# A change to a kernel

A Trainium2 kernel in raw Bass. Each change is traced through the code before it is run; then its result is given, and at the end why.

## The inputs

From the reference program:

~~~python
kernel_name = 'mk_xattn_ffn_d1_seqx_r4_9cdcb7'
~~~

The reference program's inputs, by name, type and shape:

~~~text
x: float32 [16, 128, 1024]
ctx_4096: float32 [16, 128, 1024]
L0_ffn_gate_codes: int32 [2752, 1024]
L0_ffn_gate_scales: float32 [2752, 16]
L0_ffn_up_codes: int32 [2752, 1024]
L0_ffn_up_scales: float32 [2752, 16]
L0_ffn_down_codes: int32 [1024, 2752]
L0_ffn_down_scales: float32 [1024, 43]
~~~

## The kernel

This version passes the check below. Parts that the changes do not touch are left out, as marked.

~~~python
from contextlib import ExitStack
import concourse.bass as bass
from concourse import mybir
F32 = mybir.dt.float32
F32R = mybir.dt.float32r
I32 = mybir.dt.int32
BF16 = mybir.dt.bfloat16
ALU = mybir.AluOpType
ACT = mybir.ActivationFunctionType
AX = mybir.AxisListType
P = 128
HEADS = 8
BLOCK = 64
EPS = 1e-5
WIDE = 512
XS = 2
LR = 4
LINES = [(0.30380716919898987, 1.1266502141952515), (0.1301555633544922, 0.12570476531982422),
         (0.09966795146465302, 0.014562471769750118), (0.09105003625154495, 0.0),
         (0.08134990185499191, -0.0017696022987365723), (0.09180294722318649, -0.02929653413593769),
         (0.12190717458724976, -0.16882604360580444), (0.2770431637763977, -1.2163453102111816)]
CENTRE = 7.0
class Turn:
    def __init__(self, p, k):
        self.n = p * XS + k
        self.slot = k % XS
        self.round = p + k // XS
class Steps:
    def __init__(self, sem):
        self.sem, self.base, self.local = sem, 0, 0
    def mark(self, ins):
        ins.then_inc(self.sem, 1)
        self.local += 1
        return self.base + self.local
    def enter(self, p, per, first=0):
        start = self.base + self.local - first * per
        self.base, self.local, self.start, self.per = p * per + start, 0, start, per
    def leave(self, end):
        assert self.local == self.per, (self.local, self.per)
        self.base, self.local = self.start + end * self.per, 0
def wait(eng, sem, value):
    if not (isinstance(value, int) and value <= 0):
        eng.wait_ge(sem, value)
def xattn_ffn(nc, x, ctx, gu_codes, gu_scales, d_codes, d_scales, out):
    B, C, N = x.shape
    T = B * C
    GU = gu_codes.shape[0]
    KT = d_codes.shape[0]
    HT = N // P
    TB = T // WIDE
    TT = T // P
    HALF = P // 2
    QT = WIDE // P
    FULL = KT - 1
    ITEM = HT * P
    assert C == P and ITEM == N and GU == 2 * FULL + 1 and N == 2 * WIDE and T == TB * WIDE
    assert B % XS == 0 and FULL % 2 == 1 and TB == 4
    NI = GU + KT
    x1_dram = nc.dram_tensor("x1_scratch", (B, P, N), F32).ap()
    wd_dram = nc.dram_tensor("wd_scratch", (KT, P, N), F32).ap()
    inter_dram = nc.dram_tensor("inter_scratch", (TT, P, KT, P), F32).ap()
    with ExitStack() as st:
        def sb(name, shape, dt):
            return st.enter_context(nc.sbuf_tensor(name, shape, dt))
        def sem(name):
            return st.enter_context(nc.semaphore(name))
        R1 = sb("R1", [P, 2 * HT * T], F32R)
        R2 = sb("R2", [P, 8 * ITEM], F32R)
        F = sb("F", [P, 15 * N], F32)
        ident = sb("ident", [P, P], F32)
        headmask = sb("headmask", [P, P], F32)
# ... lines 72 to 74 left out
        bn = sb("bn", [P, 2, 6], F32)
        bn2 = sb("bn2", [P, 2, 6], F32)
        mv = sb("mv", [P, 2], F32)
        mv2 = sb("mv2", [P, 2], F32)
        veps = sb("veps", [P, 1], F32)
        veps2 = sb("veps2", [P, 1], F32)
        rstd = sb("rstd", [P, 1], F32)
        rstd2 = sb("rstd2", [P, 1], F32)
        nmr = sb("nmr", [P, 1], F32)
        nmr2 = sb("nmr2", [P, 1], F32)
        nkmax = sb("nkmax", [P, 1], F32)
        ksum = sb("ksum", [P, 1], F32)
        rksum = sb("rksum", [P, 1], F32)
        rden = sb("rden", [P, HT * HEADS], F32)
        kvs = sb("kvs", [P, P], F32)
        banks = [st.enter_context(nc.psum_tensor(f"bank{i}", [P, 2, WIDE], F32)) for i in range(4)]
        xh = R1[:, 0:HT * T].rearrange("p (t n) -> p t n", t=HT)
        xl = R1[:, HT * T:2 * HT * T].rearrange("p (t n) -> p t n", t=HT)
        wgu = R2[:, :].rearrange("p (s q g n) -> p s q g n", s=2, q=2, g=2)
        def f(i, n=1):
            return F[:, i * N:(i + n) * N]
# ... lines 96 to 100 left out
        w = [f(11), f(12)]
        silu = [F[:, 13 * N + s * WIDE:13 * N + (s + 1) * WIDE] for s in range(2)]
        inter = [F[:, 14 * N + s * WIDE:14 * N + (s + 1) * WIDE] for s in range(2)]
        xs, cs = [f(13), f(0)], [f(14), f(1)]
        x1 = [f(2), f(3)]
        expq = [f(4), f(11)]
        expk, expkT, ctxT, softq, x2, rdenw = [f(5 + i) for i in range(6)]
        pT1, pT2, pT3 = [banks[i][:, :, :].rearrange("p a n -> p (a n)") for i in range(3)]
        pDen = banks[3][:, 0, 0:HT * HEADS]
        pKV = banks[3][:, 1, 0:P]
        HW = KT * WIDE
        IT = KT * P
# ... lines 113 to 116 left out
        FS = 15
# ... lines 118 to 125 left out
        GROUPS = [(0, 4), (4, 8), (8, 12), (12, FS), (FS, KT)]
        consts_ready = sem("consts_ready")
        x_in = [sem(f"x_in{s}") for s in range(XS)]
        ctx_in = [sem(f"ctx_in{s}") for s in range(XS)]
        x1_stored = [sem(f"x1_stored{s}") for s in range(XS)]
        veps_ready, rstd_ready, nmr_ready = sem("veps_ready"), sem("rstd_ready"), sem("nmr_ready")
        veps2_ready, rstd2_ready, nmr2_ready = sem("veps2_ready"), sem("rstd2_ready"), sem("nmr2_ready")
        kmax_ready, expq_ready, expk_ready = sem("kmax_ready"), sem("expq_ready"), sem("expk_ready")
        ctx_turned, ctxT_ready = sem("ctx_turned"), sem("ctxT_ready")
        expk_turned, expkT_ready = sem("expk_turned"), sem("expkT_ready")
        den_done, rden_ready, rdenw_ready = sem("den_done"), sem("rden_ready"), sem("rdenw_ready")
        rksum_ready, rden_turned = sem("rksum_ready"), sem("rden_turned")
        kv_done, kvs_ready, softq_ready = sem("kv_done"), sem("kvs_ready"), sem("softq_ready")
        attn_done, x1_ready, x2_ready = sem("attn_done"), sem("x1_ready"), sem("x2_ready")
        x2_turned, xh_ready, xl_ready = sem("x2_turned"), sem("xh_ready"), sem("xl_ready")
# ... lines 141 to 160 left out
        NCONST = 3
        LOOPS = B // XS - 1
        PAIRS = FULL // 2
        TILES = 2 * TT
        def stages(p, k):
            i = p * XS + k
            if not isinstance(i, int):
                return Turn(p, k), Turn(p, k - 1), Turn(p, k - 2)
            return [Turn(p, k - d) if 0 <= i - d < B else None for d in range(3)]
        def tokens_of(v, t):
            return v[:, :, t.n * P:(t.n + 1) * P] if isinstance(t.n, int) else v[:, :, bass.ds(t.n * P, P)]
        block = st.enter_context(nc.Block())
        @block.sync
        def _(sp):
            def load_codes(n, slot, src):
                sp.dma_start(codes[slot], src).then_inc(codes_in[slot], 16)
            def load_scales(n, slot, src):
                sp.dma_start(scales[slot], src.unsqueeze(1).to_broadcast([2, BLOCK, ITEM])).then_inc(scales_in[slot], 16)
            def at(a, i):
                return a[i] if isinstance(i, int) else a[bass.ds(i, 1)].rearrange("o p n -> (o p) n")
            def load_item(n, slot, cod, scl, i):
                wait(sp, code7_ready, n - 1)
                load_codes(n, slot, at(cod, i))
                wait(sp, w_ready, n - 1)
                load_scales(n, slot, at(scl, i))
            def load_x(t):
                sp.dma_start(xs[t.slot], at(x, t.n)).then_inc(x_in[t.slot], 16)
            def load_ctx(t):
                sp.dma_start(cs[t.slot], at(ctx, t.n)).then_inc(ctx_in[t.slot], 16)
            load_item(0, 0, gu_codes, gu_scales, 0)
            load_item(1, 1, gu_codes, gu_scales, 1)
            load_x(Turn(0, 0))
            load_ctx(Turn(0, 0))
            sp.wait_ge(wl_ready, 2)
            load_x(Turn(0, 1))
            load_ctx(Turn(0, 1))
            def mixer_turn(p, k, load):
                b, new = Turn(p, k - 1), Turn(p, k + 1)
                if stages(p, k)[2]:
                    c = Turn(p, k - 2)
                    sp.wait_ge(x1_stored[c.slot], (c.round + 1) * 16)
                if load:
                    sp.wait_ge(ctx_turned, b.n + 1)
                    sp.wait_ge(expk_ready, b.n + 1)
                    load_ctx(new)
                sp.wait_ge(x1_ready, b.n + 1)
                if load:
                    load_x(new)
                sp.dma_start(at(x1_dram, b.n), x1[b.slot]).then_inc(x1_stored[b.slot], 16)
            mixer_turn(0, 1, True)
            with sp.Fori(0, LOOPS - 1) as p:
                for k in range(2, 2 + XS):
                    mixer_turn(p, k, True)
            for k in range(2, 2 + XS + 1):
                mixer_turn(LOOPS - 1, k, k == 2)
            sp.wait_ge(xl_ready, B)
            for s in range(XS):
                sp.wait_ge(x1_stored[s], B // XS * 16)
            load_item(2, 0, d_codes, d_scales, 0)
            load_item(3, 1, gu_codes, gu_scales, 2)
            def store_block(c, tb, rows=None):
                s = tb % 2
                sp.wait_ge(blocks_done, c * TB + tb + 1 + TB)
                if rows is None:
                    dst = inter_dram[tb * QT:(tb + 1) * QT, :, bass.ds(c, 1), :].rearrange("q p o n -> p (q o) n")
                    sp.dma_start(dst, inter[s].rearrange("p (q n) -> p q n", q=QT)).then_inc(inter_stored[s], 16)
                    return
                for a in range(2):
                    dst = inter_dram[tb * QT:(tb + 1) * QT, a * HALF:(a + 1) * HALF, c, :].rearrange("q p n -> p q n")
                    sp.dma_start(dst, inter[s][0:HALF, :].rearrange("p (q n) -> p q n", q=QT)).then_inc(inter_stored[s], 16)
            def store_wd(c, par):
                sp.wait_ge(w_ready, c * 3 + 3)
                sp.dma_start(at(wd_dram, c), w[par]).then_inc(wd_stored[par], 16)
            with sp.Fori(0, PAIRS) as p:
                for j in range(2):
# ... lines 236 to 256 left out
            def load_stage(half, g):
                a, b = GROUPS[g]
                src = wd_dram[a:b, :, half * WIDE:(half + 1) * WIDE].rearrange("k p n -> p k n")
                if a < FS:
                    dst = F[:, a * WIDE:b * WIDE].rearrange("p (k n) -> p k n", n=WIDE)
                else:
                    dst = R2[:, IT:IT + (b - a) * WIDE].bitcast(F32).rearrange("p (k n) -> p k n", n=WIDE)
                sp.dma_start(dst, src).then_inc(stage_in[g], 16)
            def load_tile(t, slot, half, cols=(0, KT)):
                g = t + half * TT
                wait(sp, il_ready, g - 1)
                a, b = cols
                dst = it[slot][:, a * P:b * P].rearrange("p (k n) -> p k n", n=P)
                src = inter_dram[t] if isinstance(t, int) else \
                    inter_dram[bass.ds(t, 1)].rearrange("o p k n -> (o p) k n")
                sp.dma_start(dst, src[:, a:b, :]).then_inc(inter_in[slot], 16)
# ... lines 273 to 286 left out
            def load_x1(t, slot, half):
                sp.dma_start(xo[slot], at(x1_dram, t)[:, half * WIDE:(half + 1) * WIDE]).then_inc(x1_in[slot], 16)
            def store_y(t, slot, half):
                sp.wait_ge(y_ready, t + half * TT + 1)
                sp.dma_start(at(out, t)[:, half * WIDE:(half + 1) * WIDE], yo[slot]).then_inc(y_stored[slot], 16)
# ... lines 292 to 313 left out
        def _(pool):
            own = Steps(pool_step)
            m = [own.mark(nc.gpsimd.memset(a, v)) for a, v in
                 ((ident[:, :], 0.0), (headmask[:, :], 1.0), (headsel[:, :], 1.0), (halfneg[:, :], -0.5), (one[:, :], 1.0))]
            pool.wait_ge(pool_step, m[-1])
            nc.gpsimd.affine_select(out=ident[:, :], in_=ident[:, :], compare_op=ALU.not_equal, fill=1.0, base=0,
                                    pattern=[[-1, P]], channel_multiplier=1).then_inc(consts_ready, 1)
            D = P // HEADS
            for a, cols in ((headmask[:, :].rearrange("p (h d) -> p h d", h=HEADS), D), (headsel[:, :].unsqueeze(2), 1)):
                k = own.mark(nc.gpsimd.affine_select(out=a, in_=a, compare_op=ALU.is_ge, fill=0.0, base=0,
                                                     pattern=[[-D, HEADS], [0, cols]], channel_multiplier=1))
                pool.wait_ge(pool_step, k)
                nc.gpsimd.affine_select(out=a, in_=a, compare_op=ALU.is_ge, fill=0.0, base=D - 1,
                                        pattern=[[D, HEADS], [0, cols]], channel_multiplier=-1).then_inc(consts_ready, 1)
            def power(src_ready, n, dst, src, ready):
                pool.wait_ge(src_ready, n + 1)
                nc.gpsimd.tensor_tensor(dst, src, halfneg[:, :], ALU.pow).then_inc(ready, 1)
            def mixer_turn(p, k):
                a, b, _ = stages(p, k)
                if a:
                    power(veps_ready, a.n, rstd[:, :], veps[:, :], rstd_ready)
                if b:
                    power(veps2_ready, b.n, rstd2[:, :], veps2[:, :], rstd2_ready)
                if a:
                    pool.wait_ge(rden_ready, a.n + 1)
                    wait(pool, rden_turned, a.n)
                    nc.gpsimd.tensor_tensor(rdenw.rearrange("p (t d) -> p t d", d=D),
                                            rden[:, :].unsqueeze(2).to_broadcast([P, HT * HEADS, D]),
                                            one[:, :].unsqueeze(2).to_broadcast([P, HT * HEADS, D]),
                                            ALU.mult).then_inc(rdenw_ready, 1)
            mixer_turn(0, 0)
            mixer_turn(0, 1)
            with pool.Fori(0, LOOPS) as p:
                for k in range(2, 2 + XS):
                    mixer_turn(p, k)
            mixer_turn(LOOPS, 2)
            mixer_turn(LOOPS, 3)
        def lines_of(act, n, s, middle=None):
            act.wait_ge(code7_ready, n + 1)
            for q in range(8):
                if q < LR:
                    wait(act, lines_merged, (n - 1) * 6 + [4, 4, 5, 6][q])
                else:
                    act.wait_ge(lines_merged, n * 6 + [1, 1, 2, 3][q - LR])
                slope, offset = LINES[q]
                nc.scalar.activation(lines[q % LR], code7[s], ACT.Copy, bias=offset, scale=slope).then_inc(line_ready, 1)
                if q == LR - 1 and middle:
                    middle()
        @block.scalar
        def _(act):
            def hi_of(n, s, c, g, par):
                act.wait_ge(w_ready, n + 1)
                wait(act, up_done, (c - 1) * TB)
                nc.scalar.activation(wgu[:, par, 0, g], w[s], ACT.Copy).then_inc(wh_ready, 1)
            def mixer_turn(p, k):
                a, b, c = stages(p, k)
                if a:
                    act.wait_ge(nmr_ready, a.n + 1)
                    if c:
                        act.wait_ge(softq_ready, c.n + 1)
                    nc.scalar.activation(expq[a.slot], xs[a.slot], ACT.Exp, bias=nmr[:, :], scale=rstd[:, :]).then_inc(expq_ready, 1)
                    act.wait_ge(kmax_ready, a.n + 1)
                    wait(act, expk_turned, a.n)
                    wait(act, rksum_ready, a.n)
                    nc.scalar.activation(expk, cs[a.slot], ACT.Exp, bias=nkmax[:, :], accum_out=ksum[:, :]).then_inc(expk_ready, 1)
                if c:
                    act.wait_ge(x2_turned, c.n + 1)
                    nc.scalar.copy(tokens_of(xh, c), pT2.rearrange("p (t n) -> p t n", t=HT)).then_inc(xh_ready, 1)
                if a:
                    act.wait_ge(ctx_turned, a.n + 1)
                    wait(act, kv_done, a.n)
                    nc.scalar.copy(ctxT, pT2).then_inc(ctxT_ready, 1)
                    act.wait_ge(expk_turned, a.n + 1)
                    nc.scalar.copy(expkT, pT1).then_inc(expkT_ready, 1)
                if b:
                    act.wait_ge(nmr2_ready, b.n + 1)
                    if c:
                        act.wait_ge(x2_turned, c.n + 1)
                    nc.scalar.activation(x2, x1[b.slot], ACT.Identity, bias=nmr2[:, :], scale=rstd2[:, :]).then_inc(x2_ready, 1)
            lines_of(act, 0, 0)
            hi_of(0, 0, 0, 0, 0)
            lines_of(act, 1, 1)
            hi_of(1, 1, 0, 1, 0)
            mixer_turn(0, 0)
            mixer_turn(0, 1)
            with act.Fori(0, LOOPS) as p:
                for k in range(2, 2 + XS):
                    mixer_turn(p, k)
            mixer_turn(LOOPS, 2)
            mixer_turn(LOOPS, 3)
            def silu_of(c, tb):
                act.wait_ge(gate_done, c * TB + tb + 1)
                act.wait_ge(blocks_done, c * TB + tb - 1 + TB)
                nc.scalar.activation(silu[tb % 2], banks[tb][:, 0, :], ACT.Silu).then_inc(silu_ready, 1)
            def chunk_pair(p):
                for j in range(2):
                    c = p * 2 + j
                    n = p * 6 + 2 + 3 * j
                    lines_of(act, n, j)
                    silu_of(c, 0)
                    lines_of(act, n + 1, 1 - j)
                    silu_of(c, 1)
                    lines_of(act, n + 2, j, lambda: hi_of(n + 1, 1 - j, c + 1, 0, 1 - j))
                    hi_of(n + 2, j, c + 1, 1, 1 - j)
                    silu_of(c, 2)
                    silu_of(c, 3)
# ... lines 420 to 438 left out
            def split_weights(half):
                for g, (a, b) in enumerate(GROUPS):
                    act.wait_ge(stage_in[g], 16 * (half + 1))
                    for k in range(a, b):
                        if half:
                            act.wait_ge(down_step, KT * (TT - 1) + k + 1)
                        nc.scalar.copy(wdh[:, k, :], stage[k]).then_inc(wdh_ready, 1)
            def split_tile(g, slot, uses):
                act.wait_ge(inter_in[slot], uses)
                wait(act, down_step, (g - 1) * KT)
                nc.scalar.copy(ih[slot], it[slot]).then_inc(ih_ready, 1)
# ... lines 450 to 454 left out
            act.wait_ge(last_in[0], 16)
            nc.scalar.copy(ih[0][:, FULL * P:], it[0][:, FULL * P:]).then_inc(ih_ready, 1)
            act.wait_ge(last_in[1], 16)
            split_tile(1, 1, 16)
# ... lines 459 to 468 left out
        def _(dve):
            own = Steps(dve_step)
            def after(token):
                dve.wait_ge(dve_step, token)
            for i in range(TB):
                nc.vector.memset(bn[:, 0, i:i + 1], 0.0).then_inc(blocks_done, 1)
            def centre(n, s):
                dve.wait_ge(codes_in[s], centre_round(n))
                nc.vector.tensor_scalar(code7[s], codes[s], CENTRE, None, ALU.subtract).then_inc(code7_ready, 1)
            def centre_round(n):
                return 16 * (n // 2 + 1)
            def merge(n, s, round_, middle=None, w_free=None):
                at = lambda q: lines[q % LR]
                vt = nc.vector
                dve.wait_ge(line_ready, n * 8 + 2)
                vt.scalar_tensor_tensor(low, at(0), 0.0, at(1), ALU.min, ALU.min).then_inc(lines_merged, 1)
                for q in (2, 3):
                    dve.wait_ge(line_ready, n * 8 + q + 1)
                    dve.wait_ge(lines_merged, n * 6 + q - 1)
                    vt.tensor_tensor(low, low, at(q), ALU.min).then_inc(lines_merged, 1)
                if middle:
                    middle()
                dve.wait_ge(line_ready, n * 8 + 6)
                vt.tensor_tensor(high, at(4), at(5), ALU.max).then_inc(lines_merged, 1)
                for q in (6, 7):
                    dve.wait_ge(line_ready, n * 8 + q + 1)
# ... lines 495 to 500 left out
                dve.wait_ge(scales_in[s], round_)
                vt.tensor_tensor(w[s], w[s], scales[s], ALU.mult).then_inc(w_ready, 1)
            def lo_of(m, s, g, par):
                dve.wait_ge(wh_ready, m + 1)
                nc.vector.tensor_tensor(wgu[:, par, 1, g], w[s], wgu[:, par, 0, g].bitcast(F32), ALU.subtract).then_inc(wl_ready, 1)
            for n in range(2):
                centre(n, n)
                merge(n, n, 16)
                dve.wait_ge(w_ready, n + 1)
                lo_of(n, n, n, 0)
            def stats(src, bn_, mv_, veps_, ready):
                for i in range(2):
                    nc.vector.bn_stats(bn_[:, i, :], src[:, i * WIDE:(i + 1) * WIDE])
                dve.drain()
                after(own.mark(nc.vector.bn_aggr(mv_[:, :], bn_[:, :, :].rearrange("p a n -> p (a n)"))))
                nc.vector.tensor_scalar(veps_[:, :], mv_[:, 1:2], EPS, None, ALU.add).then_inc(ready, 1)
            def mixer_turn(p, k):
                a, b, c = stages(p, k)
                if a:
                    dve.wait_ge(x_in[a.slot], (a.round + 1) * 16)
                    stats(xs[a.slot], bn, mv, veps, veps_ready)
                    dve.wait_ge(ctx_in[a.slot], (a.round + 1) * 16)
                    nc.vector.tensor_reduce(nkmax[:, :], cs[a.slot], AX.X, ALU.max, negate=True).then_inc(kmax_ready, 1)
                    dve.wait_ge(rstd_ready, a.n + 1)
                    nc.vector.scalar_tensor_tensor(nmr[:, :], mv[:, 0:1], -1.0, rstd[:, :], ALU.mult, ALU.mult).then_inc(nmr_ready, 1)
                if b:
                    dve.wait_ge(kv_done, b.n + 1)
                    dve.wait_ge(rksum_ready, b.n + 1)
                    nc.vector.scalar_tensor_tensor(kvs[:, :], pKV, rksum[:, :], headmask[:, :], ALU.mult, ALU.mult).then_inc(kvs_ready, 1)
                if b:
                    dve.wait_ge(rden_turned, b.n + 1)
                    nc.vector.tensor_tensor(softq, expq[b.slot], pT3, ALU.mult).then_inc(softq_ready, 1)
                if c:
                    dve.wait_ge(xh_ready, c.n + 1)
                    h, l = (tokens_of(v, c) for v in (xh, xl))
                    nc.vector.tensor_tensor(l, pT2.rearrange("p (t n) -> p t n", t=HT), h.bitcast(F32), ALU.subtract).then_inc(xl_ready, 1)
                if b:
                    dve.wait_ge(attn_done, b.n + 1)
                    if not a:
                        dve.wait_ge(x1_stored[b.slot], b.round * 16)
                    nc.vector.tensor_tensor(x1[b.slot], xs[b.slot], pT1, ALU.add).then_inc(x1_ready, 1)
                    dve.wait_ge(x1_ready, b.n + 1)
                    stats(x1[b.slot], bn2, mv2, veps2, veps2_ready)
                if a:
                    dve.wait_ge(den_done, a.n + 1)
                    nc.vector.reciprocal(rden[:, :], pDen).then_inc(rden_ready, 1)
                    dve.wait_ge(expk_ready, a.n + 1)
                    nc.vector.reciprocal(rksum[:, :], ksum[:, :]).then_inc(rksum_ready, 1)
                if b:
                    dve.wait_ge(rstd2_ready, b.n + 1)
                    nc.vector.scalar_tensor_tensor(nmr2[:, :], mv2[:, 0:1], -1.0, rstd2[:, :], ALU.mult, ALU.mult).then_inc(nmr2_ready, 1)
            dve.wait_ge(consts_ready, NCONST)
            mixer_turn(0, 0)
            mixer_turn(0, 1)
            with dve.Fori(0, LOOPS) as p:
                own.enter(p, XS * 2)
                for k in range(2, 2 + XS):
                    mixer_turn(p, k)
            own.leave(LOOPS)
            mixer_turn(LOOPS, 2)
            mixer_turn(LOOPS, 3)
            def block_out(c, tb):
                dve.wait_ge(silu_ready, c * TB + tb + 1)
                dve.wait_ge(up_done, c * TB + tb + 1)
                wait(dve, inter_stored[tb % 2], c * 32 + 16 * (tb // 2))
                nc.vector.tensor_tensor(inter[tb % 2], silu[tb % 2], banks[tb][:, 1, :], ALU.mult).then_inc(blocks_done, 1)
            centre(2, 0)
            def chunk_pair(p):
                for j in range(2):
                    c = p * 2 + j
                    n = p * 6 + 2 + 3 * j
                    def centre_in(k, s):
                        dve.wait_ge(codes_in[s], p * 48 + 16 * (k // 2 + 1))
                        nc.vector.tensor_scalar(code7[s], codes[s], CENTRE, None, ALU.subtract).then_inc(code7_ready, 1)
                    def round_in(k):
                        return p * 48 + 16 * (k // 2 + 1)
# ... lines 577 to 581 left out
                    def middle():
                        dve.wait_ge(w_ready, n + 2)
                        lo_of(c * 2 + 2, 1 - j, 0, 1 - j)
                        centre_in(k + 3, 1 - j)
# ... lines 586 to 596 left out
            def centre_last(n, s):
                dve.wait_ge(codes_in[s], 16 * (n // 2 + 1))
                nc.vector.tensor_scalar(code7[s], codes[s], CENTRE, None, ALU.subtract).then_inc(code7_ready, 1)
# ... lines 600 to 613 left out
            def split_weights(half):
                for k in range(KT):
                    dve.wait_ge(wdh_ready, half * KT + k + 1)
                    nc.vector.tensor_tensor(wdl[:, k, :], stage[k], wdh[:, k, :].bitcast(F32), ALU.subtract).then_inc(wdl_ready, 1)
            def lo_full(slot):
                h = ih[slot].bitcast(F32)
                return nc.vector.tensor_tensor(il[slot][:, 0:FULL * P], it[slot][:, 0:FULL * P], h[:, 0:FULL * P], ALU.subtract)
            def lo_last(slot):
                h = ih[slot].bitcast(F32)
                nc.vector.tensor_tensor(ih[slot][HALF:P, FULL * P:], it[slot][HALF:P, FULL * P:], h[HALF:P, FULL * P:],
                                        ALU.subtract).then_inc(il_ready, 1)
            def split_tile(g, slot):
                dve.wait_ge(ih_ready, g + 1)
                lo_full(slot)
                lo_last(slot)
            def tile_out(g, slot, uses):
                dve.wait_ge(down_step, (g + 1) * KT)
                dve.wait_ge(x1_in[slot], uses)
                wait(dve, y_stored[slot], uses - 16)
                nc.vector.tensor_tensor(yo[slot], xo[slot], banks[slot][:, 0, :], ALU.add).then_inc(y_ready, 1)
# ... lines 634 to 660 left out
        def _(pe):
            def turn_tiles(dst, src):
                for t in range(HT):
                    i = pe.transpose(dst[:, t * P:(t + 1) * P], src[:, t * P:(t + 1) * P], ident[:, :])
                return i
            def mixer_turn(p, k):
                a, b, c = stages(p, k)
                if b:
                    pe.wait_ge(ctxT_ready, b.n + 1)
                    pe.wait_ge(expkT_ready, b.n + 1)
                    for t in range(HT):
                        i = pe.matmul(pKV, expkT[:, t * P:(t + 1) * P], ctxT[:, t * P:(t + 1) * P],
                                      start=(t == 0), stop=(t == HT - 1))
                    i.then_inc(kv_done, 1)
                    pe.wait_ge(rdenw_ready, b.n + 1)
                    turn_tiles(pT3, rdenw).then_inc(rden_turned, 1)
                if c:
                    pe.wait_ge(x2_ready, c.n + 1)
                    pe.wait_ge(ctxT_ready, min(c.n + 2, B) if isinstance(c.n, int) else c.n + 2)
                    turn_tiles(pT2, x2).then_inc(x2_turned, 1)
                if a:
                    pe.wait_ge(expq_ready, a.n + 1)
                    wait(pe, rden_ready, a.n)
                    for t in range(HT):
                        i = pe.matmul(pDen[:, t * HEADS:(t + 1) * HEADS], expq[a.slot][:, t * P:(t + 1) * P], headsel[:, :],
                                      start=True, stop=True)
                    i.then_inc(den_done, 1)
                if b:
                    pe.wait_ge(kvs_ready, b.n + 1)
                    pe.wait_ge(softq_ready, b.n + 1)
                    for h in range(2):
                        i = pe.matmul(pT1[:, h * WIDE:(h + 1) * WIDE], kvs[:, :], softq[:, h * WIDE:(h + 1) * WIDE],
                                      start=True, stop=True)
                    i.then_inc(attn_done, 1)
                if a:
                    pe.wait_ge(ctx_in[a.slot], (a.round + 1) * 16)
                    if c:
                        pe.wait_ge(xl_ready, c.n + 1)
                    turn_tiles(pT2, cs[a.slot]).then_inc(ctx_turned, 1)
                    pe.wait_ge(expk_ready, a.n + 1)
                    if b:
                        pe.wait_ge(x1_ready, b.n + 1)
                    turn_tiles(pT1, expk).then_inc(expk_turned, 1)
            pe.wait_ge(consts_ready, NCONST)
            mixer_turn(0, 0)
            mixer_turn(0, 1)
            with pe.Fori(0, LOOPS) as p:
                for k in range(2, 2 + XS):
                    mixer_turn(p, k)
            mixer_turn(LOOPS, 2)
            mixer_turn(LOOPS, 3)
            def products(dst, par, g, tb):
                for t in range(HT):
                    hi, lo = (wgu[:, par, q, g, t * P:(t + 1) * P] for q in range(2))
                    cols = slice(tb * WIDE, (tb + 1) * WIDE)
                    pe.matmul(dst, hi, xh[:, t, cols], start=(t == 0), stop=False)
                    pe.matmul(dst, hi, xl[:, t, cols], start=False, stop=False)
                    i = pe.matmul(dst, lo, xh[:, t, cols], start=False, stop=(t == HT - 1))
                return i
            def chunk(c, par):
                for tb in range(TB):
                    pe.wait_ge(blocks_done, c * TB + tb + 1)
                    if tb == 0:
                        pe.wait_ge(wl_ready, c * 2 + 1)
                    products(banks[tb][:, 0, :], par, 0, tb).then_inc(gate_done, 1)
                    if tb == 0:
                        pe.wait_ge(wl_ready, c * 2 + 2)
                    products(banks[tb][:, 1, :], par, 1, tb).then_inc(up_done, 1)
            pe.wait_ge(xl_ready, B)
            with pe.Fori(0, PAIRS) as p:
                for j in range(2):
# ... lines 732 to 775 left out
def kernel(x, ctx_4096, L0_ffn_gate_codes, L0_ffn_gate_scales, L0_ffn_up_codes, L0_ffn_up_scales,
# ... lines 777 to 780 left out
    x, ctx = np.ascontiguousarray(x), np.ascontiguousarray(ctx_4096)
    I, H = L0_ffn_gate_codes.shape
    full, half = I // P, I % P
    def turned(codes, scales, a, b):
        c = np.asarray(codes)[a:b].T.reshape(H // P, P, b - a).transpose(1, 0, 2)
        s = np.asarray(scales)[a:b].T.reshape(H // P, 2, b - a).transpose(1, 0, 2)
        return c, s
# ... lines 788 to 804 left out
    for name, a in arrays.items():
        ins[f"in_{name}"] = np.ascontiguousarray(a)
        args.append(nc.dram_tensor(f"in_{name}", a.shape, mybir.dt.from_np(a.dtype), kind="ExternalInput").ap())
    out = nc.dram_tensor("out_y", x.shape, F32, kind="ExternalOutput").ap()
# ... lines 809 to 812 left out
~~~

## The check

Each version is built for the chip and then run in the instruction-level simulator with its race detector on. The run must end, and the outputs must be finite and agree with the reference within bounds. A version can fail by a data race, a semaphore race, a deadlock, NaN or inf, wrong values, a read of memory that it has not written, or a refusal by the build. The simulator fills memory that was never written with NaN and refuses most reads of bytes that still belong to an earlier tile. The race detector takes semaphore waits and drains, with what follows from them, as order. Queue order serves between TensorE's matmuls and transposes, except in the row-tile case below; on another engine it does not order a compute instruction's write after an earlier compute instruction's read, whatever the distance. It also counts as data races, when nothing orders them, two engines on one PSUM bank and 32-partition quadrant, reads included; two matmuls from different row tiles of one tiling mode into one bank and quadrant; and two Pool instructions in which different Q7 cores both read or both write the same 16 partitions, the cores being counted from each operand's start partition. A wait on an engine's compute instruction covers its earlier compute instructions. Most reads of SBUF or PSUM bytes last written under another tensor's name are refused, padding included.

## Change 1, to the kernel above

~~~diff
--- before.py
+++ after.py
@@ -13,18 +13,18 @@
 BLOCK = 64
 EPS = 1e-5
 WIDE = 512
-XS = 2
+XS = 4
 LR = 4
 LINES = [(0.30380716919898987, 1.1266502141952515), (0.1301555633544922, 0.12570476531982422),
          (0.09966795146465302, 0.014562471769750118), (0.09105003625154495, 0.0),
          (0.08134990185499191, -0.0017696022987365723), (0.09180294722318649, -0.02929653413593769),
          (0.12190717458724976, -0.16882604360580444), (0.2770431637763977, -1.2163453102111816)]
 CENTRE = 7.0
-class Turn:
-    def __init__(self, p, k):
-        self.n = p * XS + k
-        self.slot = k % XS
-        self.round = p + k // XS
+class Batch:
+    def __init__(self, p, j):
+        self.n = p * XS + j
+        self.xslot, self.xround = j % XS, p + j // XS
+        self.slot, self.round = j % 2, p * (XS // 2) + j // 2
 class Steps:
     def __init__(self, sem):
         self.sem, self.base, self.local = sem, 0, 0
@@ -54,7 +54,7 @@
     FULL = KT - 1
     ITEM = HT * P
     assert C == P and ITEM == N and GU == 2 * FULL + 1 and N == 2 * WIDE and T == TB * WIDE
-    assert B % XS == 0 and FULL % 2 == 1 and TB == 4
+    assert B % XS == 0 and B >= 2 * XS and FULL % 2 == 1 and TB == 4
     NI = GU + KT
     x1_dram = nc.dram_tensor("x1_scratch", (B, P, N), F32).ap()
     wd_dram = nc.dram_tensor("wd_scratch", (KT, P, N), F32).ap()
@@ -84,7 +84,7 @@
         nmr2 = sb("nmr2", [P, 1], F32)
         nkmax = sb("nkmax", [P, 1], F32)
         ksum = sb("ksum", [P, 1], F32)
-        rksum = sb("rksum", [P, 1], F32)
+        rksum = [sb(f"rksum{s}", [P, 1], F32) for s in range(2)]
         rden = sb("rden", [P, HT * HEADS], F32)
         kvs = sb("kvs", [P, P], F32)
         banks = [st.enter_context(nc.psum_tensor(f"bank{i}", [P, 2, WIDE], F32)) for i in range(4)]
@@ -101,11 +101,12 @@
         w = [f(11), f(12)]
         silu = [F[:, 13 * N + s * WIDE:13 * N + (s + 1) * WIDE] for s in range(2)]
         inter = [F[:, 14 * N + s * WIDE:14 * N + (s + 1) * WIDE] for s in range(2)]
-        xs, cs = [f(13), f(0)], [f(14), f(1)]
+        xs, cs = [f(13), f(10), f(0), f(12)], [f(14), f(1)]
         x1 = [f(2), f(3)]
         expq = [f(4), f(11)]
-        expk, expkT, ctxT, softq, x2, rdenw = [f(5 + i) for i in range(6)]
-        pT1, pT2, pT3 = [banks[i][:, :, :].rearrange("p a n -> p (a n)") for i in range(3)]
+        expk, expkT, ctxT, x2, rdenw = [f(5 + i) for i in range(5)]
+        pAttn, pX2T, pCtxT = [banks[i][:, :, :].rearrange("p a n -> p (a n)") for i in range(3)]
+        pRdenT, pExpkT = pAttn, pCtxT
         pDen = banks[3][:, 0, 0:HT * HEADS]
         pKV = banks[3][:, 1, 0:P]
         HW = KT * WIDE
@@ -126,8 +127,8 @@
         GROUPS = [(0, 4), (4, 8), (8, 12), (12, FS), (FS, KT)]
         consts_ready = sem("consts_ready")
         x_in = [sem(f"x_in{s}") for s in range(XS)]
-        ctx_in = [sem(f"ctx_in{s}") for s in range(XS)]
-        x1_stored = [sem(f"x1_stored{s}") for s in range(XS)]
+        ctx_in = [sem(f"ctx_in{s}") for s in range(2)]
+        x1_free = [sem(f"x1_free{s}") for s in range(2)]
         veps_ready, rstd_ready, nmr_ready = sem("veps_ready"), sem("rstd_ready"), sem("nmr_ready")
         veps2_ready, rstd2_ready, nmr2_ready = sem("veps2_ready"), sem("rstd2_ready"), sem("nmr2_ready")
         kmax_ready, expq_ready, expk_ready = sem("kmax_ready"), sem("expq_ready"), sem("expk_ready")
@@ -162,11 +163,22 @@
         LOOPS = B // XS - 1
         PAIRS = FULL // 2
         TILES = 2 * TT
-        def stages(p, k):
-            i = p * XS + k
-            if not isinstance(i, int):
-                return Turn(p, k), Turn(p, k - 1), Turn(p, k - 2)
-            return [Turn(p, k - d) if 0 <= i - d < B else None for d in range(3)]
+        def batch(p, k, d):
+            if isinstance(p, int) and not 0 <= p * XS + k - d < B:
+                return None
+            return Batch(p, k - d)
+        def mixer(engine, turn, stages, before=None, after=None):
+            for k in range(XS):
+                turn(0, k)
+            with engine.Fori(0, LOOPS) as p:
+                if before:
+                    before(p)
+                for k in range(XS, 2 * XS):
+                    turn(p, k)
+            if after:
+                after()
+            for k in range(XS, XS + stages - 1):
+                turn(LOOPS, k)
         def tokens_of(v, t):
             return v[:, :, t.n * P:(t.n + 1) * P] if isinstance(t.n, int) else v[:, :, bass.ds(t.n * P, P)]
         block = st.enter_context(nc.Block())
@@ -183,39 +195,32 @@
                 load_codes(n, slot, at(cod, i))
                 wait(sp, w_ready, n - 1)
                 load_scales(n, slot, at(scl, i))
-            def load_x(t):
-                sp.dma_start(xs[t.slot], at(x, t.n)).then_inc(x_in[t.slot], 16)
-            def load_ctx(t):
-                sp.dma_start(cs[t.slot], at(ctx, t.n)).then_inc(ctx_in[t.slot], 16)
+            def load_x(b):
+                sp.dma_start(xs[b.xslot], at(x, b.n)).then_inc(x_in[b.xslot], 16)
+            def load_ctx(b):
+                sp.dma_start(cs[b.slot], at(ctx, b.n)).then_inc(ctx_in[b.slot], 16)
             load_item(0, 0, gu_codes, gu_scales, 0)
             load_item(1, 1, gu_codes, gu_scales, 1)
-            load_x(Turn(0, 0))
-            load_ctx(Turn(0, 0))
+            def mixer_turn(p, k):
+                b, old = batch(p, k, 0), batch(p, k, XS)
+                if old:
+                    sp.wait_ge(x1_ready, old.n + 1)
+                if b and batch(p, k, 2):
+                    load_x(b)
+                    sp.wait_ge(ctx_turned, b.n - 1)
+                    sp.wait_ge(expk_ready, b.n - 1)
+                    load_ctx(b)
+                if old:
+                    sp.dma_start(at(x1_dram, old.n), x1[old.slot]).then_inc(x1_free[old.slot], 16)
+            load_x(Batch(0, 0))
+            load_ctx(Batch(0, 0))
             sp.wait_ge(wl_ready, 2)
-            load_x(Turn(0, 1))
-            load_ctx(Turn(0, 1))
-            def mixer_turn(p, k, load):
-                b, new = Turn(p, k - 1), Turn(p, k + 1)
-                if stages(p, k)[2]:
-                    c = Turn(p, k - 2)
-                    sp.wait_ge(x1_stored[c.slot], (c.round + 1) * 16)
-                if load:
-                    sp.wait_ge(ctx_turned, b.n + 1)
-                    sp.wait_ge(expk_ready, b.n + 1)
-                    load_ctx(new)
-                sp.wait_ge(x1_ready, b.n + 1)
-                if load:
-                    load_x(new)
-                sp.dma_start(at(x1_dram, b.n), x1[b.slot]).then_inc(x1_stored[b.slot], 16)
-            mixer_turn(0, 1, True)
-            with sp.Fori(0, LOOPS - 1) as p:
-                for k in range(2, 2 + XS):
-                    mixer_turn(p, k, True)
-            for k in range(2, 2 + XS + 1):
-                mixer_turn(LOOPS - 1, k, k == 2)
+            load_x(Batch(0, 1))
+            load_ctx(Batch(0, 1))
+            mixer(sp, mixer_turn, XS + 1)
             sp.wait_ge(xl_ready, B)
-            for s in range(XS):
-                sp.wait_ge(x1_stored[s], B // XS * 16)
+            for s in range(2):
+                sp.wait_ge(x1_free[s], 16 + B // 2 * 16)
             load_item(2, 0, d_codes, d_scales, 0)
             load_item(3, 1, gu_codes, gu_scales, 2)
             def store_block(c, tb, rows=None):
@@ -329,25 +334,21 @@
                 pool.wait_ge(src_ready, n + 1)
                 nc.gpsimd.tensor_tensor(dst, src, halfneg[:, :], ALU.pow).then_inc(ready, 1)
             def mixer_turn(p, k):
-                a, b, _ = stages(p, k)
-                if a:
+                a, b, c = batch(p, k, 0), batch(p, k, 3), batch(p, k, 1)
+                if a:
+                    wait(pool, expq_ready, a.n)
                     power(veps_ready, a.n, rstd[:, :], veps[:, :], rstd_ready)
                 if b:
+                    wait(pool, x2_ready, b.n)
                     power(veps2_ready, b.n, rstd2[:, :], veps2[:, :], rstd2_ready)
-                if a:
-                    pool.wait_ge(rden_ready, a.n + 1)
-                    wait(pool, rden_turned, a.n)
+                if c:
+                    pool.wait_ge(rden_ready, c.n + 1)
+                    wait(pool, rden_turned, c.n)
                     nc.gpsimd.tensor_tensor(rdenw.rearrange("p (t d) -> p t d", d=D),
                                             rden[:, :].unsqueeze(2).to_broadcast([P, HT * HEADS, D]),
                                             one[:, :].unsqueeze(2).to_broadcast([P, HT * HEADS, D]),
                                             ALU.mult).then_inc(rdenw_ready, 1)
-            mixer_turn(0, 0)
-            mixer_turn(0, 1)
-            with pool.Fori(0, LOOPS) as p:
-                for k in range(2, 2 + XS):
-                    mixer_turn(p, k)
-            mixer_turn(LOOPS, 2)
-            mixer_turn(LOOPS, 3)
+            mixer(pool, mixer_turn, 4)
         def lines_of(act, n, s, middle=None):
             act.wait_ge(code7_ready, n + 1)
             for q in range(8):
@@ -366,41 +367,32 @@
                 wait(act, up_done, (c - 1) * TB)
                 nc.scalar.activation(wgu[:, par, 0, g], w[s], ACT.Copy).then_inc(wh_ready, 1)
             def mixer_turn(p, k):
-                a, b, c = stages(p, k)
+                a, b, c = batch(p, k, 0), batch(p, k, 3), batch(p, k, 2)
                 if a:
                     act.wait_ge(nmr_ready, a.n + 1)
-                    if c:
-                        act.wait_ge(softq_ready, c.n + 1)
-                    nc.scalar.activation(expq[a.slot], xs[a.slot], ACT.Exp, bias=nmr[:, :], scale=rstd[:, :]).then_inc(expq_ready, 1)
+                    wait(act, attn_done, a.n - 1)
+                    nc.scalar.activation(expq[a.slot], xs[a.xslot], ACT.Exp, bias=nmr[:, :], scale=rstd[:, :]).then_inc(expq_ready, 1)
                     act.wait_ge(kmax_ready, a.n + 1)
                     wait(act, expk_turned, a.n)
                     wait(act, rksum_ready, a.n)
                     nc.scalar.activation(expk, cs[a.slot], ACT.Exp, bias=nkmax[:, :], accum_out=ksum[:, :]).then_inc(expk_ready, 1)
-                if c:
-                    act.wait_ge(x2_turned, c.n + 1)
-                    nc.scalar.copy(tokens_of(xh, c), pT2.rearrange("p (t n) -> p t n", t=HT)).then_inc(xh_ready, 1)
+                if b:
+                    act.wait_ge(x2_turned, b.n + 1)
+                    nc.scalar.copy(tokens_of(xh, b), pX2T.rearrange("p (t n) -> p t n", t=HT)).then_inc(xh_ready, 1)
                 if a:
                     act.wait_ge(ctx_turned, a.n + 1)
                     wait(act, kv_done, a.n)
-                    nc.scalar.copy(ctxT, pT2).then_inc(ctxT_ready, 1)
+                    nc.scalar.copy(ctxT, pCtxT).then_inc(ctxT_ready, 1)
                     act.wait_ge(expk_turned, a.n + 1)
-                    nc.scalar.copy(expkT, pT1).then_inc(expkT_ready, 1)
-                if b:
-                    act.wait_ge(nmr2_ready, b.n + 1)
-                    if c:
-                        act.wait_ge(x2_turned, c.n + 1)
-                    nc.scalar.activation(x2, x1[b.slot], ACT.Identity, bias=nmr2[:, :], scale=rstd2[:, :]).then_inc(x2_ready, 1)
+                    nc.scalar.copy(expkT, pExpkT).then_inc(expkT_ready, 1)
+                if c:
+                    act.wait_ge(nmr2_ready, c.n + 1)
+                    nc.scalar.activation(x2, x1[c.slot], ACT.Identity, bias=nmr2[:, :], scale=rstd2[:, :]).then_inc(x2_ready, 1)
             lines_of(act, 0, 0)
             hi_of(0, 0, 0, 0, 0)
             lines_of(act, 1, 1)
             hi_of(1, 1, 0, 1, 0)
-            mixer_turn(0, 0)
-            mixer_turn(0, 1)
-            with act.Fori(0, LOOPS) as p:
-                for k in range(2, 2 + XS):
-                    mixer_turn(p, k)
-            mixer_turn(LOOPS, 2)
-            mixer_turn(LOOPS, 3)
+            mixer(act, mixer_turn, 4)
             def silu_of(c, tb):
                 act.wait_ge(gate_done, c * TB + tb + 1)
                 act.wait_ge(blocks_done, c * TB + tb - 1 + TB)
@@ -472,6 +464,8 @@
                 dve.wait_ge(dve_step, token)
             for i in range(TB):
                 nc.vector.memset(bn[:, 0, i:i + 1], 0.0).then_inc(blocks_done, 1)
+            for s in range(2):
+                nc.vector.memset(bn[:, 1, s:s + 1], 0.0).then_inc(x1_free[s], 16)
             def centre(n, s):
                 dve.wait_ge(codes_in[s], centre_round(n))
                 nc.vector.tensor_scalar(code7[s], codes[s], CENTRE, None, ALU.subtract).then_inc(code7_ready, 1)
@@ -515,50 +509,44 @@
                 after(own.mark(nc.vector.bn_aggr(mv_[:, :], bn_[:, :, :].rearrange("p a n -> p (a n)"))))
                 nc.vector.tensor_scalar(veps_[:, :], mv_[:, 1:2], EPS, None, ALU.add).then_inc(ready, 1)
             def mixer_turn(p, k):
-                a, b, c = stages(p, k)
-                if a:
-                    dve.wait_ge(x_in[a.slot], (a.round + 1) * 16)
-                    stats(xs[a.slot], bn, mv, veps, veps_ready)
+                a, b, c, d, e = [batch(p, k, i) for i in range(5)]
+                if a:
+                    dve.wait_ge(x_in[a.xslot], (a.xround + 1) * 16)
+                    stats(xs[a.xslot], bn, mv, veps, veps_ready)
+                if d:
+                    dve.wait_ge(attn_done, d.n + 1)
+                    dve.wait_ge(x1_free[d.slot], (d.round + 1) * 16)
+                    nc.vector.tensor_tensor(x1[d.slot], xs[d.xslot], pAttn, ALU.add).then_inc(x1_ready, 1)
+                    dve.wait_ge(x1_ready, d.n + 1)
+                    stats(x1[d.slot], bn2, mv2, veps2, veps2_ready)
+                if a:
+                    dve.wait_ge(rstd_ready, a.n + 1)
+                    nc.vector.scalar_tensor_tensor(nmr[:, :], mv[:, 0:1], -1.0, rstd[:, :], ALU.mult, ALU.mult).then_inc(nmr_ready, 1)
+                if c:
+                    dve.wait_ge(kv_done, c.n + 1)
+                    dve.wait_ge(rksum_ready, c.n + 1)
+                    nc.vector.scalar_tensor_tensor(kvs[:, :], pKV, rksum[c.slot][:, :], headmask[:, :], ALU.mult, ALU.mult).then_inc(kvs_ready, 1)
+                if b:
+                    dve.wait_ge(expk_ready, b.n + 1)
+                    nc.vector.reciprocal(rksum[b.slot][:, :], ksum[:, :]).then_inc(rksum_ready, 1)
+                if c:
+                    dve.wait_ge(rden_turned, c.n + 1)
+                    nc.vector.tensor_tensor(expq[c.slot], expq[c.slot], pRdenT, ALU.mult).then_inc(softq_ready, 1)
+                if a:
                     dve.wait_ge(ctx_in[a.slot], (a.round + 1) * 16)
                     nc.vector.tensor_reduce(nkmax[:, :], cs[a.slot], AX.X, ALU.max, negate=True).then_inc(kmax_ready, 1)
-                    dve.wait_ge(rstd_ready, a.n + 1)
-                    nc.vector.scalar_tensor_tensor(nmr[:, :], mv[:, 0:1], -1.0, rstd[:, :], ALU.mult, ALU.mult).then_inc(nmr_ready, 1)
+                if d:
+                    dve.wait_ge(rstd2_ready, d.n + 1)
+                    nc.vector.scalar_tensor_tensor(nmr2[:, :], mv2[:, 0:1], -1.0, rstd2[:, :], ALU.mult, ALU.mult).then_inc(nmr2_ready, 1)
+                if e:
+                    dve.wait_ge(xh_ready, e.n + 1)
+                    h, l = (tokens_of(v, e) for v in (xh, xl))
+                    nc.vector.tensor_tensor(l, pX2T.rearrange("p (t n) -> p t n", t=HT), h.bitcast(F32), ALU.subtract).then_inc(xl_ready, 1)
                 if b:
-                    dve.wait_ge(kv_done, b.n + 1)
-                    dve.wait_ge(rksum_ready, b.n + 1)
-                    nc.vector.scalar_tensor_tensor(kvs[:, :], pKV, rksum[:, :], headmask[:, :], ALU.mult, ALU.mult).then_inc(kvs_ready, 1)
-                if b:
-                    dve.wait_ge(rden_turned, b.n + 1)
-                    nc.vector.tensor_tensor(softq, expq[b.slot], pT3, ALU.mult).then_inc(softq_ready, 1)
-                if c:
-                    dve.wait_ge(xh_ready, c.n + 1)
-                    h, l = (tokens_of(v, c) for v in (xh, xl))
-                    nc.vector.tensor_tensor(l, pT2.rearrange("p (t n) -> p t n", t=HT), h.bitcast(F32), ALU.subtract).then_inc(xl_ready, 1)
-                if b:
-                    dve.wait_ge(attn_done, b.n + 1)
-                    if not a:
-                        dve.wait_ge(x1_stored[b.slot], b.round * 16)
-                    nc.vector.tensor_tensor(x1[b.slot], xs[b.slot], pT1, ALU.add).then_inc(x1_ready, 1)
-                    dve.wait_ge(x1_ready, b.n + 1)
-                    stats(x1[b.slot], bn2, mv2, veps2, veps2_ready)
-                if a:
-                    dve.wait_ge(den_done, a.n + 1)
+                    dve.wait_ge(den_done, b.n + 1)
                     nc.vector.reciprocal(rden[:, :], pDen).then_inc(rden_ready, 1)
-                    dve.wait_ge(expk_ready, a.n + 1)
-                    nc.vector.reciprocal(rksum[:, :], ksum[:, :]).then_inc(rksum_ready, 1)
-                if b:
-                    dve.wait_ge(rstd2_ready, b.n + 1)
-                    nc.vector.scalar_tensor_tensor(nmr2[:, :], mv2[:, 0:1], -1.0, rstd2[:, :], ALU.mult, ALU.mult).then_inc(nmr2_ready, 1)
             dve.wait_ge(consts_ready, NCONST)
-            mixer_turn(0, 0)
-            mixer_turn(0, 1)
-            with dve.Fori(0, LOOPS) as p:
-                own.enter(p, XS * 2)
-                for k in range(2, 2 + XS):
-                    mixer_turn(p, k)
-            own.leave(LOOPS)
-            mixer_turn(LOOPS, 2)
-            mixer_turn(LOOPS, 3)
+            mixer(dve, mixer_turn, 5, lambda p: own.enter(p, XS * 2), lambda: own.leave(LOOPS))
             def block_out(c, tb):
                 dve.wait_ge(silu_ready, c * TB + tb + 1)
                 dve.wait_ge(up_done, c * TB + tb + 1)
@@ -664,20 +652,15 @@
                     i = pe.transpose(dst[:, t * P:(t + 1) * P], src[:, t * P:(t + 1) * P], ident[:, :])
                 return i
             def mixer_turn(p, k):
-                a, b, c = stages(p, k)
+                a, b, c = [batch(p, k, i) for i in range(3)]
+                if a:
+                    pe.wait_ge(ctx_in[a.slot], (a.round + 1) * 16)
+                    wait(pe, expkT_ready, a.n)
+                    turn_tiles(pCtxT, cs[a.slot]).then_inc(ctx_turned, 1)
                 if b:
-                    pe.wait_ge(ctxT_ready, b.n + 1)
-                    pe.wait_ge(expkT_ready, b.n + 1)
-                    for t in range(HT):
-                        i = pe.matmul(pKV, expkT[:, t * P:(t + 1) * P], ctxT[:, t * P:(t + 1) * P],
-                                      start=(t == 0), stop=(t == HT - 1))
-                    i.then_inc(kv_done, 1)
                     pe.wait_ge(rdenw_ready, b.n + 1)
-                    turn_tiles(pT3, rdenw).then_inc(rden_turned, 1)
-                if c:
-                    pe.wait_ge(x2_ready, c.n + 1)
-                    pe.wait_ge(ctxT_ready, min(c.n + 2, B) if isinstance(c.n, int) else c.n + 2)
-                    turn_tiles(pT2, x2).then_inc(x2_turned, 1)
+                    wait(pe, x1_ready, b.n)
+                    turn_tiles(pRdenT, rdenw).then_inc(rden_turned, 1)
                 if a:
                     pe.wait_ge(expq_ready, a.n + 1)
                     wait(pe, rden_ready, a.n)
@@ -685,30 +668,29 @@
                         i = pe.matmul(pDen[:, t * HEADS:(t + 1) * HEADS], expq[a.slot][:, t * P:(t + 1) * P], headsel[:, :],
                                       start=True, stop=True)
                     i.then_inc(den_done, 1)
+                    pe.wait_ge(expk_ready, a.n + 1)
+                    pe.wait_ge(ctxT_ready, a.n + 1)
+                    turn_tiles(pExpkT, expk).then_inc(expk_turned, 1)
                 if b:
                     pe.wait_ge(kvs_ready, b.n + 1)
                     pe.wait_ge(softq_ready, b.n + 1)
                     for h in range(2):
-                        i = pe.matmul(pT1[:, h * WIDE:(h + 1) * WIDE], kvs[:, :], softq[:, h * WIDE:(h + 1) * WIDE],
+                        i = pe.matmul(pAttn[:, h * WIDE:(h + 1) * WIDE], kvs[:, :], expq[b.slot][:, h * WIDE:(h + 1) * WIDE],
                                       start=True, stop=True)
                     i.then_inc(attn_done, 1)
                 if a:
-                    pe.wait_ge(ctx_in[a.slot], (a.round + 1) * 16)
-                    if c:
-                        pe.wait_ge(xl_ready, c.n + 1)
-                    turn_tiles(pT2, cs[a.slot]).then_inc(ctx_turned, 1)
-                    pe.wait_ge(expk_ready, a.n + 1)
-                    if b:
-                        pe.wait_ge(x1_ready, b.n + 1)
-                    turn_tiles(pT1, expk).then_inc(expk_turned, 1)
+                    pe.wait_ge(expkT_ready, a.n + 1)
+                    wait(pe, kvs_ready, a.n)
+                    for t in range(HT):
+                        i = pe.matmul(pKV, expkT[:, t * P:(t + 1) * P], ctxT[:, t * P:(t + 1) * P],
+                                      start=(t == 0), stop=(t == HT - 1))
+                    i.then_inc(kv_done, 1)
+                if c:
+                    pe.wait_ge(x2_ready, c.n + 1)
+                    wait(pe, xl_ready, c.n)
+                    turn_tiles(pX2T, x2).then_inc(x2_turned, 1)
             pe.wait_ge(consts_ready, NCONST)
-            mixer_turn(0, 0)
-            mixer_turn(0, 1)
-            with pe.Fori(0, LOOPS) as p:
-                for k in range(2, 2 + XS):
-                    mixer_turn(p, k)
-            mixer_turn(LOOPS, 2)
-            mixer_turn(LOOPS, 3)
+            mixer(pe, mixer_turn, 3)
             def products(dst, par, g, tb):
                 for t in range(HT):
                     hi, lo = (wgu[:, par, q, g, t * P:(t + 1) * P] for q in range(2))
~~~

### Trace

1. The diff, in order.
- `XS` goes from 2 to 4. `Turn` becomes `Batch`, with `xslot`/`xround` modulo 4 and `slot`/`round` modulo 2.
- The assert gains `B >= 2 * XS`.
- `rksum` becomes two tensors.
- `xs` becomes f13, f10, f0, f12; `cs` stays f14, f1. `softq` goes, so x2 moves to f8 and rdenw to f9.
- PSUM: pAttn/pRdenT use bank0, pX2T bank1, pCtxT/pExpkT bank2; pDen and pKV stay in bank3.
- `x_in` has 4 semaphores. `x1_stored` becomes `x1_free`, primed by two memsets with an increment of 16.
- `stages` becomes `batch` plus a `mixer` driver.
- The SP, Pool, Act, DVE and PE turns are reordered. The softmax product is written into `expq` in place.

2. Trip counts. T = 4*512 = 2048 and P = 128, so B = 16 and LOOPS = 3. `mixer` runs turns 0..3, loop turns 4..15, then from 16. In the loop the smallest j is 4-4 = 0, so no batch is negative. The last turns are PE 17 (c = 15), Act and Pool 18 (d = 3, batch 15), DVE 19 (e = 15) and SP 19 (old = 15). Every batch leaves every stage. Batch 15 as `Batch(3, 3)`: slot 1, round 6+1 = 7, xslot 3, xround 3. The counts agree.

3. `own` marks. Each full turn marks twice (a and d stats), so a loop trip gives 8 = `XS * 2`. The prologue marks 4+1 = 5, which `enter` takes into `start`. The assert in `leave` holds.

4. Does any buffer move collide with the weight work before it? x0 and ctx0 load early into f13 and f14, as before. f10 and f1, then f0 and f12, load after `sp.wait_ge(wl_ready, 2)`. That follows both `lo_of` reads of `w`, and through `wh_ready` the Act reads. f12 = w[1] is therefore free. The layout of codes and lines is left out, but the DVE and Act uses of the first two items precede that wait. x2 in f8 and rdenw in f9 are written only after chains through `nmr2_ready` and `rden_ready`.

5. `x1_free`. The memset makes it 16. DVE batch 0 waits 16; batch 2 (round 1) waits 32, met only once the batch 0 store lands. Batch 15 waits 128. The final SP wait is 16 + 8*16 = 144, and memset plus 8 stores give 144. Each store is issued after `x1_ready` for its batch, so after that round's wait; no early increment can stand in. The Trainium skill (DMA: Bandwidth & Descriptors) says to dedicate a semaphore to DMA and have it 0 at first DMA use. Here a DVE instruction raises it first, by 16. That stays a residual risk: the arithmetic and ordering are sound, and no printed line shows a refusal.

6. The bn memsets: could they race with `bn_stats`? DVE's waits on its own `w_ready` in the opening weight items come later and cover them.

7. x loads. Turn 4 waits `x1_ready` >= 1 before overwriting xs[0]. DVE's stats came earlier on DVE; Act's read came before attention through den, rden, rdenw and softq. Closed. cs: load 4 waits `ctx_turned` >= 3 and `expk_ready` >= 3, which cover batch 2 in slot 0. The `nkmax` read precedes expk through `kmax_ready`. `x_in` and `ctx_in` never have two loads in flight on one semaphore.

8. Does Act's x2 read of x1[n] finish before DVE writes x1[n+2]? `x1_free` covers only the store. DVE also waits `attn_done` for n+2, issued in PE turn n+3, while PE turn n+2 waits `x2_ready` for n. Closed.

9. In-place expq. DVE waits `rden_turned` for c, downstream of `den_done` for c, so the den matmuls have finished reading. PE attention waits `softq_ready`. Act rewrites the slot after `wait(act, attn_done, a.n - 1)`, covering batch a-2. Closed.

10. PSUM.
- pRdenT(b) waits `x1_ready` >= b.n, so the read of pAttn(b-1) is over; attn(b) waits `softq_ready`.
- pCtxT(a) waits `expkT_ready` >= a.n, and pExpkT waits `ctxT_ready`.
- pX2T(c) waits `xl_ready` >= c.n, and DVE reads it after `xh_ready`, so Act and DVE do not meet there.
- pKV waits `kvs_ready`, pDen waits `rden_ready`; they lie in different 2 KiB banks.
No pair is open.

11. Small tensors.
- rstd is rewritten after `expq_ready`, rstd2 after `x2_ready`. nmr and nmr2 follow through those powers.
- nkmax(a) follows DVE's `expk_ready` wait for a-1, now earlier in the turn. ksum waits `rksum_ready`.
- kvs(c) follows `attn_done` for c-1, waited in the same DVE turn.
- rden(b) follows `rden_turned` for b-1, so Pool has read the old value.
- Same-engine write after read: mv and mv2 are rewritten by `bn_aggr` behind `dve.drain()`. rksum[s] for batch b is written in turn b+1, the last read of that slot is in turn b, and turn b+1 drains first. In turn 16, where a is absent, batch 13's stats still drain.
- x2 is rewritten after `x2_turned` for the previous batch; ctxT and expkT after `kv_done`.

12. Deadlock? Take middle turn k. PE attention for k-1 needs `kvs_ready` and `softq_ready` from DVE turn k+1. Before these, DVE needs x(k+1), loaded by SP after x1(k-3) from DVE turn k; attention k-2 from PE turn k-1; rstd(k+1) from Pool, which needs expq(k), early in Act turn k. It also needs expk(k), in the same Act turn, and rdenT(k-1), earlier in PE turn k. The Act copies feeding PE turn k need only transposes placed before attention. PE's x2(k-2) needs nmr2(k-2) of DVE turn k+1, whose rstd2 comes from Pool turn k+1 after the early power. Its `xl_ready` wait on k-3 is met by DVE turn k+1, from xh(k-3) in Act turn k. No cycle appears.

13. The first turns: could DVE turn 1 stall? It needs expk(0), kmax(0) and den(0), all from turn 0. PE turn 0 kv needs no later item. PE turn 1 attention of batch 0 needs DVE turn 2, whose x2 load waits for nothing beyond the first loads. Free.

14. Leaving the mixer. SP waits `xl_ready` 16 and both stores before new codes; PE waits `xl_ready` 16 before products. Batch 15's xl follows x2T, x1, attention and rden, so banks and F regions are free. Later use is partly left out (chunk_pair, tile) and not judged.

15. Weighing: no race, cycle or value error follows from the printed lines. The riskiest new access is the in-place write of `expq`, closed by `dve.wait_ge(rden_turned, c.n + 1)` and `wait(act, attn_done, a.n - 1)`. The primed DMA semaphore remains the only doubt. The version is expected to pass.

Verdict before the run: it passes the check (chance of passing: 82 in 100).

### Result

The version passed the check.

## Why change 1 passed

A near version failed with a data race:

~~~text
RaceCondition: Single-core race (core 0)
WRITE(rksum) without proper synchronization with prior op READ(rksum) which is DVE instruction #46, but this WRITE is only synchronized with DVE instructions through #44.
Prior Instruction I-1609 : DVE TensorScalarPtr wait:S[rksum_ready]>=1 out=[dt.float32@kvs_set:[[128, 128], [1, 128]]] in=[dt.float32@bank3_set+512:[[1024, 128], [1, 128]], dt.float32@rksum_set:[[1, 128], [1, 1]], dt.float32@headmask_set:[[128, 128], [1, 128]]] op0=AluOpType.mult reverse0=False op1=AluOpType.mult reverse1=False apply_transpose=False is_tensor_scalar_addr=False is_scalar_tensor_tensor=True is_tensor_tensor_scan=False negate_second_output=False  update:S[kvs_ready]++1
[cut]
~~~

From that version to this one:

~~~diff
--- before.py
+++ after.py
@@ -85,5 +85,5 @@
         nkmax = sb("nkmax", [P, 1], F32)
         ksum = sb("ksum", [P, 1], F32)
-        rksum = sb("rksum", [P, 1], F32)
+        rksum = [sb(f"rksum{s}", [P, 1], F32) for s in range(2)]
         rden = sb("rden", [P, HT * HEADS], F32)
         kvs = sb("kvs", [P, P], F32)
@@ -526,8 +526,8 @@
                     dve.wait_ge(kv_done, c.n + 1)
                     dve.wait_ge(rksum_ready, c.n + 1)
-                    nc.vector.scalar_tensor_tensor(kvs[:, :], pKV, rksum[:, :], headmask[:, :], ALU.mult, ALU.mult).then_inc(kvs_ready, 1)
+                    nc.vector.scalar_tensor_tensor(kvs[:, :], pKV, rksum[c.slot][:, :], headmask[:, :], ALU.mult, ALU.mult).then_inc(kvs_ready, 1)
                 if b:
                     dve.wait_ge(expk_ready, b.n + 1)
-                    nc.vector.reciprocal(rksum[:, :], ksum[:, :]).then_inc(rksum_ready, 1)
+                    nc.vector.reciprocal(rksum[b.slot][:, :], ksum[:, :]).then_inc(rksum_ready, 1)
                 if c:
                     dve.wait_ge(rden_turned, c.n + 1)
~~~

The easiest place to break was `rksum`. In one DVE turn the new order reads it for batch c in the `kvs` product, then writes it for batch b with `reciprocal`; only `dve.wait_ge(expk_ready, b.n + 1)` stands between. The check's rule decides: on an engine other than TensorE, queue order does not order a compute instruction's write after an earlier compute instruction's read.

The near version had one `rksum`. Its message names the read as DVE #46, waiting `rksum_ready` >= 1, so batch 0 in turn 2; the write was ordered only through #44. The writer's line is cut from the message; it is a `reciprocal`, since only that line writes `rksum`, and by the order of the turn the next one, for batch 1.

Here `rksum[c.slot]` and `rksum[b.slot]` are different tensors, because b and c are neighbouring batches and `slot` is `j % 2`. The slot written in turn k was last read in turn k-1. Between them `stats` issues `dve.drain()` for batch k or k-3; in turn 16 batch 13 supplies it.

In the starting kernel one `rksum` was safe: after the read came `dve.wait_ge(x1_ready, b.n + 1)` and the drain in `stats(x1[b.slot], ...)`, both before the `reciprocal`.

The trace in hindsight. The forecast was right. Step 11 decided it: it places the write in turn b+1, the slot's last read in turn b, and the drain between them.

Step 12 is false in "need only transposes placed before attention": the `ctxT` copy also has `wait(act, kv_done, a.n)`, met by the matmul for batch k-1 in PE turn k-1. That is earlier, so no cycle arises.

Step 13 is false in "waits for nothing beyond the first loads": the load of batch 2 also stands behind `sp.wait_ge(wl_ready, 2)`.

The pass settles step 5's doubt about the primed `x1_free` for this check; on a chip it is not run. Steps 4 and 14 touch left-out lines, and both say so.

To carry over. When a reordering of stages on VectorE puts a small tensor's rewrite right after its read, check for a drain or a wait covering that read; a second slot helps only if one stands between the uses of each slot.
